# A change to a kernel

A Trainium2 kernel in raw Bass. Each change is traced through the code before it is run; then its result is given, and at the end why.

## The inputs

From the reference program:

~~~python
kernel_name = 'mk_recurrent_d1_jaxref_r8_0afde5'
~~~

The reference program's inputs, by name, type and shape:

~~~text
L0_attn_x: float32 [32, 256, 128]
L0_attn_ln1_w: float32 [128]
L0_attn_ln1_b: float32 [128]
L0_attn_ln2_w: float32 [128]
L0_attn_ln2_b: float32 [128]
L0_attn_time_decay: float32 [128]
L0_attn_time_first: float32 [128]
L0_attn_tmk: float32 [128]
L0_attn_tmv: float32 [128]
L0_attn_tmr: float32 [128]
L0_attn_att_kw: float32 [128, 128]
L0_attn_att_vw: float32 [128, 128]
L0_attn_att_rw: float32 [128, 128]
L0_attn_att_ow: float32 [128, 128]
L0_attn_f_tmk: float32 [128]
L0_attn_f_tmr: float32 [128]
L0_attn_f_kw: float32 [512, 128]
L0_attn_f_rw: float32 [128, 128]
L0_attn_f_vw: float32 [128, 512]
L0_ffn_gate_w: float32 [8, 128]
L0_ffn_shared_gate: float32 [256, 128]
L0_ffn_shared_up: float32 [256, 128]
L0_ffn_shared_down: float32 [128, 256]
L0_ffn_r_gate: float32 [8, 256, 128]
L0_ffn_r_up: float32 [8, 256, 128]
L0_ffn_r_down: float32 [8, 128, 256]
~~~

## The kernel

This version passes the check below. Parts that the changes do not touch are left out, as marked.

~~~python
import concourse.bass as bass
from concourse import mybir
from contextlib import ExitStack
BATCH, SEQ, CH = 32, 256, 128
TOKENS = BATCH * SEQ
P = 128
CHUNK = 512
BPC = CHUNK // SEQ
TPC = CHUNK // P
CHUNKS = TOKENS // CHUNK
TILES = TOKENS // P
FFN = 512
FQ = FFN // P
EXPERTS = 8
EF = 256
EQ = EF // P
GROUP = 4
GT = GROUP * TPC
XTILES = TILES + EXPERTS - 1
XROW = CH + 4
EXW = 2 * EF + EQ * CH
NOWHERE = 1 << 20
EPS = 1e-5
NEG = -1e38
NXS, NEW, NXH, NHX, AHEAD = 12, 5, 8, 3, 4
(V_G1, V_B1, V_G2, V_B2, V_DECAY, V_FIRST, V_TMK, V_TMV, V_TMR, V_FTMK, V_FTMR, V_W) = range(12)
NVEC = 11
K_ID, K_TRI, K_ONE, K_E8, K_CAP, K_TILE, K_TOK = 0, 128, 256, 384, 392, 456, 536
NCST = K_TOK + TILES
EARLY, LATE = 14, 16
E_STEP = 6
def plan():
    steps = [[[] for _ in range(8)] for _ in range(CHUNKS + 2)]
    shared = [("S", m, q) for m in range(EARLY) for q in range(2)] + [("D", EARLY - 1, 0)]
    for k in range(8):
        steps[0][k].append(shared.pop(0))
    for i in range(1, E_STEP):
        for k in (0, 2, 4, 6):
            steps[i][k].append(shared.pop(0))
    steps[E_STEP][0] += shared
    slots = [("E", n) for n in range(-2, XTILES + 2)]
    steps[E_STEP][0] += slots[:2]
    slots = slots[2:]
    width = 9
    for n, slot in enumerate(slots):
        place = n * 8 * width // len(slots)
        steps[E_STEP + place // 8][place % 8].append(slot)
    late = [("S", m, q) for m in range(EARLY, LATE) for q in range(2)] + [("D", LATE - 1, 0)]
    for k, item in zip((0, 1, 2, 3, 4), late):
        steps[CHUNKS][k].append(item)
    for c in range(6):
        steps[CHUNKS - 1][c + 2].append(("Z", c))
    for c in range(6, CHUNKS - 3):
        steps[CHUNKS][c - 6].append(("Z", c))
    for c in range(CHUNKS - 3, CHUNKS + 1):
        steps[CHUNKS + 1][0].append(("Z", c))
    return steps
PLAN = plan()
def program(nc, x, vecs, cst, att_w, f_kw, f_vw, gate_w, sh_up, sh_dn, ex_w, out):
    f32, i32 = mybir.dt.float32, mybir.dt.int32
    ALU, ACT, AX = mybir.AluOpType, mybir.ActivationFunctionType, mybir.AxisListType
    xs_dram = nc.dram_tensor("tokens_by_expert", [XTILES * P, XROW], f32, kind="Internal").ap()
    routed_dram = nc.dram_tensor("routed_out", [TOKENS, CH], f32, kind="Internal").ap()
    ctx = ExitStack()
    with ctx:
        def sb(name, width, dt=f32):
            return ctx.enter_context(nc.sbuf_tensor(name, [P, width], dt))
        def sem(name):
            return ctx.enter_context(nc.semaphore(name))
        def bank(name):
            return ctx.enter_context(nc.psum_tensor(name, [P, CHUNK], f32))
        XN = sb("xn", TILES * XROW)
        XT = sb("xt", TOKENS)
        VEC = sb("vectors", 12)
        CST = sb("consts", NCST)
        ATT = sb("att", 5 * CH)
        FKW = sb("fkw", FFN)
        FVW = sb("fvw", FQ * CH)
        GW = sb("gw", EXPERTS)
        SUP = sb("sup", 2 * EF)
        SDN = sb("sdn", EQ * CH)
        PAD = sb("pad_row", XROW)
        R2 = sb("r2", TILES)
        POS = sb("pos", TILES, i32)
        ET = sb("expert_of_tile", 80, i32)
        NH = sb("minus_half", TILES)
        XI = [sb(f"xi{u}", CHUNK) for u in range(4)]
        BS = [sb(f"bs{u}", TPC * 6) for u in range(2)]
        MV = sb("mv", TILES * 2)
        NM, VE, RS, NB, V2 = (sb(n, TILES) for n in ("nm", "ve", "rs", "nb", "v2"))
        MX, POSF = sb("mx", TILES), sb("posf", TILES)
        RT = sb("rt", 8 * EXPERTS)
        Z1, D1 = sb("z1", CHUNK), sb("d1", CHUNK)
        H1 = sb("h1", BPC * (SEQ + 1))
        XK, XV, XR = sb("xk", CHUNK), sb("xv", CHUNK), sb("xr", CHUNK)
        PP, E1, E2, EV = (sb(n, BPC * (SEQ + 1)) for n in ("pp", "e1", "e2", "ev"))
        BA = sb("bb_aa", 2 * BPC * (SEQ + 1))
        BB, AA = (BA[:, k * BPC * (SEQ + 1):(k + 1) * BPC * (SEQ + 1)] for k in range(2))
        DN, TV = sb("den_num", 2 * CHUNK), sb("tanh_d_and_value", 2 * CHUNK)
        (DEN, NUM), (TT, N2) = ((t[:, 0:CHUNK], t[:, CHUNK:2 * CHUNK]) for t in (DN, TV))
        DD, LQ = sb("dd", CHUNK), sb("lq", CHUNK)
        TR, RW = sb("tr", CHUNK), sb("rw", CHUNK)
        X2, Z2 = sb("x2", CHUNK), sb("z2", CHUNK)
# ... lines 104 to 106 left out
        TF, UU = sb("tf", CHUNK), D2
        RK = sb("rk", 2 * CHUNK)
        KK = sb("kk", FQ * CHUNK)
        CAND, OH, CUM = (KK[:, k * TILES * EXPERTS:(k + 1) * TILES * EXPERTS] for k in range(3))
        TG = [sb(f"tg{q}", CHUNK) for q in range(EQ)]
        HS = [sb(f"hs{u}", EQ * CHUNK) for u in range(2)]
        XS = [sb(f"xs{u}", XROW) for u in range(NXS)]
        EW = [sb(f"ew{u}", EXW) for u in range(NEW)]
        XH = [sb(f"xh{u}", P + CH) for u in range(NXH)]
        PX = [sb(f"px{u}", EF) for u in range(2)]
        HX = [sb(f"hx{u}", EF) for u in range(NHX)]
        RR = [EW[u][:, 0:CHUNK] for u in range(4)]
        BK, BV = bank("bank_k"), bank("bank_v")
        FA, FB = bank("bank_fa"), bank("bank_fb")
        FBA = (FB, FA)
        BO = bank("bank_out")
        RING = [bank(f"bank_ring{u}") for u in range(3)]
        GU, BX = RING[0:2], RING[2]
        s_w = sem("vectors_constants_router_loaded")
        s_wa = sem("attention_and_shared_weights_loaded")
        s_fill = sem("xs_dram_filled")
        s_pad = sem("pad_row_made")
# ... lines 129 to 135 left out
        s_xn, s_xnt, s_xt = sem("xn_made"), sem("xn_transposed"), sem("xt_made")
        s_v2, s_r2 = sem("xn_variance"), sem("r2")
        s_w0, s_w1 = sem("decay_exp"), sem("decay_negated")
        s_lg, s_rt, s_oh, s_rm = sem("logits"), sem("routing_chain"), sem("routing_side_chain"), sem("routing_prefix")
        s_sc = sem("scores_made")
        s_sct = [sem(f"rows_of_chunk{c}_scattered") for c in range(CHUNKS)]
        s_z1, s_z1t, s_h1, s_d1, s_mix = sem("z1"), sem("z1_transposed"), sem("h1"), sem("d1"), sem("mixed")
# ... lines 143 to 165 left out
        s_out = [sem(f"out_stored{u}") for u in range(4)]
        ident = CST[:, K_ID:K_ID + P]
        def vec(n):
            return VEC[:, n:n + 1]
        def tiles(ap):
            return ap.rearrange("p (j c) -> p j c", j=TPC)
        def batches(ap):
            return ap.rearrange("p (b t) -> p b t", b=BPC)
        def now(t):
            return t[:, :].rearrange("p (b t) -> p b t", b=BPC)[:, :, 1:SEQ + 1]
        def before(t):
            return t[:, :].rearrange("p (b t) -> p b t", b=BPC)[:, :, 0:SEQ]
        def per_tile(ap):
            return ap.unsqueeze(2).to_broadcast([P, TPC, CH])
        def part(t, c, w):
            return t[:, c * w:(c + 1) * w]
        rows_of_xn = XN[:, :].rearrange("p (n c) -> p n c", c=XROW)
        def xn(c):
            return rows_of_xn[:, c * TPC:(c + 1) * TPC, 0:CH]
        def xn_tile(t):
            return XN[:, t * XROW:t * XROW + CH]
        def stats(t, a, b):
            v = t[:, 2 * a:2 * b].rearrange("p (j s) -> p s j", s=2)
            return v[:, 0, :], v[:, 1, :]
        def rows(dram, c):
            return dram[c * CHUNK:(c + 1) * CHUNK, :].rearrange("(j p) c -> p j c", p=P)
        RT_CHOSEN = 4 * (CHUNKS // GROUP)
        RT_COUNTED = RT_CHOSEN + EXPERTS + 1
        RT_PLACED = RT_COUNTED + 12
        RT_DONE = RT_PLACED + 2
        def sent(n):
            return sum(1 for m in range(2, n) if m % NXH == n % NXH)
        def ring(k):
            return RING[k % 3]
# ... lines 200 to 205 left out
        def settle(eng):
            eng.sem_inc(s_settled, 1)
        @block.sync
        def _(sp):
            def load_x(c):
                if c >= 4:
                    sp.wait_ge(s_xn, c - 3)
                sp.dma_start(tiles(XI[c % 4][:, :]), rows(x, c)).then_inc(s_xi[c % 4], 16)
# ... lines 214 to 248 left out
            def load_final_routed(c):
                if c >= 4:
                    sp.wait_ge(s_fy, c - 3)
                sp.dma_start(tiles(RR[c % 4]), rows(routed_dram, c)).then_inc(s_fr_in[c % 4], 16)
            def store(c):
                sp.wait_ge(s_fo, c + 1)
                sp.dma_start(rows(out, c), xn(c)).then_inc(s_out[c % 4], 16)
# ... lines 256 to 272 left out
        def _(pe):
            def first_transpose(c):
                pe.wait_ge(s_xn, c + 1)
                if c >= 2:
                    pe.wait_ge(s_xt, c - 1)
                b = (BO, BV)[c % 2]
                for j in range(TPC):
                    last = nc.tensor.transpose(part(b, j, P), xn_tile(c * TPC + j), ident)
                last.then_inc(s_xnt, 1)
            def logits(c):
                pe.wait_ge(s_xt, c + 1)
                g = c // GROUP
                if c % GROUP == 0 and g > 1:
                    pe.wait_ge(s_rt, 4 * (g - 2) + 2)
                for j in range(TPC):
                    t = c * TPC + j
                    last = nc.tensor.matmul(part(FBA[g % 2], t % GT, EXPERTS), part(XT, t, P), GW[:, :],
                                            start=True, stop=True)
                last.then_inc(s_lg, 1)
            def routing_prefix():
                pe.wait_ge(s_rt, RT_COUNTED)
                nc.tensor.matmul(FB[:, 0:EXPERTS], CST[:, K_TRI:K_TRI + P], RT[:, 0:EXPERTS], start=True, stop=True)
                nc.tensor.matmul(FB[:, EXPERTS:2 * EXPERTS], CST[:, K_ONE:K_ONE + P], RT[:, 0:EXPERTS],
                                 start=True, stop=True).then_inc(s_rm, 1)
            def z1_transpose(c):
                pe.wait_ge(s_z1, c + 1)
                if c > 0:
                    pe.wait_ge(s_d, c)
                for j in range(TPC):
                    last = nc.tensor.transpose(part(BK, j, P), part(Z1, j, P), ident)
                last.then_inc(s_z1t, 1)
            def key_value(c):
                pe.wait_ge(s_mix, 3 * c + 1)
                nc.tensor.matmul(BK[:, :], part(ATT, 0, CH), XK[:, :], start=True, stop=True).then_inc(s_k, 1)
                pe.wait_ge(s_mix, 3 * c + 2)
                if c > 0:
                    pe.wait_ge(s_n2, c)
                else:
                    pe.wait_ge(s_xt, CHUNKS)
                nc.tensor.matmul(BV[:, :], part(ATT, 1, CH), XV[:, :], start=True, stop=True).then_inc(s_v, 1)
            def receptance(c):
                pe.wait_ge(s_mix, 3 * c + 3)
                if c > 1:
                    pe.wait_ge(s_rk, 4 * c - 5)
                elif c > 0:
                    pe.wait_ge(s_tr, c)
                else:
                    pe.wait_ge(s_rt, RT_CHOSEN - 2)
                nc.tensor.matmul(FA[:, :], part(ATT, 2, CH), XR[:, :], start=True, stop=True).then_inc(s_r, 1)
            def attention_out(c):
                pe.wait_ge(s_rw, c + 1)
                if c > 0:
                    pe.wait_ge(s_rk, 4 * c)
                else:
                    pe.wait_ge(s_rt, RT_DONE)
                for j in range(TPC):
                    last = nc.tensor.matmul(part(FB, j, CH), part(RW, j, P), part(ATT, 3, CH), start=True, stop=True)
                last.then_inc(s_att, 1)
# ... lines 331 to 340 left out
            def ffn_key(c, q):
# ... lines 342 to 344 left out
                elif q == 1:
                    pe.wait_ge(s_tf, c + 1)
                else:
                    pe.wait_ge(s_rk, 4 * c + q - 1)
                nc.tensor.matmul((FA, FB)[q % 2][:, :], part(FKW, q, P), XK2[:, :], start=True, stop=True)\
# ... lines 350 to 359 left out
            def shared_down(m):
# ... lines 361 to 366 left out
                last.then_inc(s_sd, 1)
            def shared_part(m, q):
                if q == 0:
                    if m == EARLY:
                        pe.wait_ge(s_hx, XTILES)
                        pe.wait_ge(s_xh, XTILES + 4)
                    if m > 1:
                        pe.wait_ge(s_sh, m - 1)
                    elif m == 0:
                        pe.wait_ge(s_xt, 1)
                else:
                    pe.wait_ge(s_tg, 2 * m + 1)
                nc.tensor.matmul(ring(5 * m + 3 * q)[:, :], part(SUP, q, P), part(XT, m, CHUNK), start=True, stop=True)\
                  .then_inc(s_sg, 1)
                if q == 1:
                    pe.wait_ge(s_hs, 2 * m + 1)
                elif m > 0:
                    pe.wait_ge(s_tg, 2 * m)
                nc.tensor.matmul(ring(5 * m + 3 * q + 1)[:, :], part(SUP, EQ + q, P), part(XT, m, CHUNK),
                                 start=True, stop=True).then_inc(s_su, 1)
                if q == 0 and m not in (0, EARLY):
                    shared_down(m - 1)
            def expert_slot(n):
                if n == -2:
                    pe.wait_ge(s_hs, 2 * EARLY)
                    pe.wait_ge(s_sh, EARLY)
                if 0 <= n < XTILES:
                    pe.wait_ge(s_xh, n + 1)
# ... lines 395 to 414 left out
                                                start=(q == 0), stop=(q == EQ - 1))
                    last.then_inc(s_dn, 1)
            def fill(i, k):
                for kind, n, q in [(item + (0,))[:3] for item in PLAN[i][k]]:
                    if kind == "S":
                        shared_part(n, q)
                    elif kind == "D":
                        shared_down(n)
                    elif kind == "E":
                        expert_slot(n)
            def step(i):
                C, P1 = 0 < i <= CHUNKS, i + 1 < CHUNKS
                if C:
                    attention_out(i - 1)
                if P1:
                    z1_transpose(i + 1)
                fill(i, 0)
                fill(i, 1)
                fill(i, 2)
                if i == 0:
                    routing_prefix()
                fill(i, 3)
                fill(i, 4)
                if C:
                    z2_transpose(i - 1)
                fill(i, 5)
                fill(i, 6)
                if C:
                    ffn_receptance(i - 1)
                fill(i, 7)
                if C:
                    ffn_key(i - 1, 0)
                    ffn_key(i - 1, 1)
                if P1:
                    key_value(i + 1)
                if C:
                    ffn_key(i - 1, 2)
                    ffn_key(i - 1, 3)
                if P1:
                    receptance(i + 1)
                if C:
                    ffn_value(i - 1)
            pe.wait_ge(s_w, 16 * 3)
            for c in range(CHUNKS):
                first_transpose(c)
                if c > 0:
                    logits(c - 1)
                if c == 9:
                    z1_transpose(0)
            logits(CHUNKS - 1)
            pe.wait_ge(s_wa, 16 * 5)
            pe.wait_ge(s_half, 1)
            key_value(0)
            receptance(0)
            for i in range(CHUNKS + 1):
                step(i)
        @block.scalar
        def _(act):
            for dst, src, s in ((VEC[:, 0:NVEC], vecs, s_w), (CST[:, :], cst, s_w), (GW[:, :], gate_w, s_w),
                                (ATT[:, :], att_w, s_wa), (SUP[:, :], sh_up, s_wa), (SDN[:, :], sh_dn, s_wa),
                                (FKW[:, :], f_kw, s_wa), (FVW[:, :], f_vw, s_wa)):
                act.dma_start(dst, src).then_inc(s, 16)
            def first_xn(c):
                act.wait_ge(s_nb, c + 1)
                for j in range(TPC):
                    t = c * TPC + j
                    last = nc.scalar.activation(xn_tile(t), part(XI[c % 4], j, P), ACT.Identity,
                                                bias=NB[:, t:t + 1], scale=RS[:, t:t + 1])
                last.then_inc(s_xn, 1)
            def first_xt(c):
                act.wait_ge(s_xnt, c + 1)
                nc.scalar.activation(part(XT, c, CHUNK), (BO, BV)[c % 2][:, :], ACT.Copy).then_inc(s_xt, 1)
            def second_rstd(a, b, n):
                act.wait_ge(s_v2, 3 * n + 3)
                nc.scalar.activation(R2[:, a:b], V2[:, a:b], ACT.Ln).then_inc(s_r2, 1)
                act.wait_ge(s_r2, 2 * n + 1)
                nc.scalar.activation(R2[:, a:b], R2[:, a:b], ACT.Exp, scale=-0.5).then_inc(s_r2, 1)
            def scores():
                act.wait_ge(s_rt, RT_CHOSEN - 3)
                act.wait_ge(s_tok, 1)
                nc.scalar.activation(rows_of_xn[:, :, CH + 1], MX[:, :], ACT.Sigmoid).then_inc(s_sc, 1)
            def make_h1(c):
                act.wait_ge(s_z1t, c + 1)
                if c > 0:
                    act.wait_ge(s_mix, 3 * c)
                nc.scalar.activation(now(H1), batches(BK[:, :]), ACT.Identity, bias=vec(V_B1), scale=vec(V_G1))\
                  .then_inc(s_h1, 1)
            def decays(c):
                act.wait_ge(s_b, c + 1)
                nc.scalar.activation(now(E2), now(E2), ACT.Exp).then_inc(s_e2, 1)
                act.wait_ge(s_a, c + 1)
                nc.scalar.activation(now(E1), now(E1), ACT.Exp).then_inc(s_e1, 1)
            def tanh_d(c):
                act.wait_ge(s_d, c + 1)
                if c > 0:
                    act.wait_ge(s_num, c)
                nc.scalar.activation(TT, DD[:, :], ACT.Tanh, scale=0.5).then_inc(s_tt, 1)
            def receptance(c):
                act.wait_ge(s_r, c + 1)
                if c > 0:
                    act.wait_ge(s_tn, c)
                nc.scalar.activation(TR[:, :], FA[:, :], ACT.Tanh, scale=0.5).then_inc(s_tr, 1)
            def inverse_of_den(c):
                act.wait_ge(s_num, c + 1)
                if c > 0:
                    act.wait_ge(s_rw, c)
                nc.scalar.activation(LQ[:, :], DEN, ACT.Ln, bias=CST[:, K_ONE:K_ONE + 1]).then_inc(s_lq, 1)
                act.wait_ge(s_lq, c + 1)
                nc.scalar.activation(LQ[:, :], LQ[:, :], ACT.Exp, scale=-1.0).then_inc(s_iq, 1)
            def make_z2(c):
                act.wait_ge(s_nb2, c + 1)
                if c > 0:
                    act.wait_ge(s_z2t, c)
                for j in range(TPC):
                    nc.scalar.activation(part(Z2, j, P), part(X2, j, P), ACT.Identity,
                                         bias=SM2[:, 2 * TPC + j:2 * TPC + j + 1],
                                         scale=SM2[:, TPC + j:TPC + j + 1]).then_inc(s_z2, 1)
            def make_h2(c):
                act.wait_ge(s_z2t, c + 1)
                if c > 0:
                    act.wait_ge(s_mix2, 2 * c)
                nc.scalar.activation(now(H2), batches(FB[:, :]), ACT.Identity, bias=vec(V_B2), scale=vec(V_G2))\
                  .then_inc(s_h2, 1)
            def ffn_tanh(c):
                act.wait_ge(s_fr, c + 1)
                if c > 0:
                    act.wait_ge(s_u, c)
                nc.scalar.activation(TF[:, :], FB[:, :], ACT.Tanh, scale=0.5).then_inc(s_tf, 1)
            def ffn_relu(c, q):
                act.wait_ge(s_fk, 4 * c + q + 1)
# ... lines 545 to 554 left out
            def shared_out(m):
                act.wait_ge(s_sd, m + 1)
                nc.scalar.activation(part(XT, m, CHUNK), ring(5 * (m + 1) + 2)[:, :], ACT.Copy).then_inc(s_sh, 1)
            def shared_part(m, q):
                act.wait_ge(s_sg, 2 * m + q + 1)
                if m > 0:
                    act.wait_ge(s_hs, 2 * m + q - 1)
                nc.scalar.activation(TG[q][:, :], ring(5 * m + 3 * q)[:, :], ACT.Silu).then_inc(s_tg, 1)
                if q == 0 and m not in (0, EARLY):
                    shared_out(m - 1)
            def scale_rows(n):
                act.wait_ge(s_xs[n % NXS], 16 * (n // NXS + 1))
                xs = XS[n % NXS]
                nc.scalar.activation(xs[:, 0:CH], xs[:, 0:CH], ACT.Identity, scale=xs[:, CH + 1:CH + 2])\
                  .then_inc(s_xsc, 1)
            def expert_slot(n):
                if n == -2:
                    for t in range(3):
                        scale_rows(t)
                a = 0 if n + 2 < XTILES else P
                b = P + CH if n >= 2 else P
                transposed(act, n + 2)
                if n >= 2:
                    act.wait_ge(s_gu, n - 1)
                if n >= 2 + NXH:
                    act.wait_ge(s_yo[n % NXH], 16 * sent(n))
                nc.scalar.activation(XH[n % NXH][:, a:b], BX[:, a:b], ACT.Copy).then_inc(s_xh, 1)
                if 0 <= n < XTILES:
                    act.wait_ge(s_gu, n + 1)
                    nc.scalar.activation(PX[n % 2][:, :], GU[n % 2][:, 0:EF], ACT.Silu).then_inc(s_px, 1)
                if 3 <= n + 4 < XTILES:
                    scale_rows(n + 4)
            def final_part(c):
                if c < CHUNKS:
                    act.wait_ge(s_fy, c + 1)
                    nc.scalar.activation(part(XT, c, CHUNK), part(XT, c, CHUNK), ACT.Silu).then_inc(s_fw, 1)
            def fill(i, k):
                for kind, n, q in [(item + (0,))[:3] for item in PLAN[i][k]]:
                    if kind == "S":
                        shared_part(n, q)
                    elif kind == "D":
                        shared_out(n)
                    elif kind == "E":
                        expert_slot(n)
                    elif kind == "Z":
                        final_part(n)
            def step(i):
                C, T, P1 = 0 < i <= CHUNKS, i < CHUNKS, i + 1 < CHUNKS
                fill(i, 0)
                if P1:
                    make_h1(i + 1)
                if T:
                    tanh_d(i)
                fill(i, 1)
                if C:
                    make_z2(i - 1)
                fill(i, 2)
                fill(i, 3)
                if T:
                    receptance(i)
                fill(i, 4)
                if C:
                    make_h2(i - 1)
                fill(i, 5)
                fill(i, 6)
                if C:
                    ffn_tanh(i - 1)
                fill(i, 7)
                if T:
                    nc.scalar.preload_act_table_set("natural_log_exp_and_others")
                if C:
                    ffn_relu(i - 1, 0)
                    ffn_relu(i - 1, 1)
                    ffn_square(i - 1, 0)
                if T:
                    inverse_of_den(i)
                if C:
                    ffn_relu(i - 1, 2)
                    ffn_relu(i - 1, 3)
                    ffn_square(i - 1, 2)
                if P1:
                    decays(i + 1)
                if T:
                    nc.scalar.preload_act_table_set("silu_and_others")
            nc.scalar.preload_act_table_set("natural_log_exp_and_others")
            act.wait_ge(s_w, 16 * 3)
            nc.scalar.activation(vec(V_W), vec(V_DECAY), ACT.Exp).then_inc(s_w0, 1)
            for c in range(CHUNKS):
                first_xn(c)
                if c > 0:
                    first_xt(c - 1)
                if c == 5:
                    second_rstd(0, GT, 0)
                    act.wait_ge(s_wa, 16 * 5)
                    nc.scalar.activation(part(ATT, 3, CH), part(ATT, 3, CH), ACT.Copy, scale=0.5).then_inc(s_half, 1)
                if c == 10:
                    act.wait_ge(s_init, 3)
                    make_h1(0)
            first_xt(CHUNKS - 1)
            second_rstd(GT, TILES, 1)
            decays(0)
            scores()
            nc.scalar.preload_act_table_set("silu_and_others")
            for i in range(CHUNKS + 2):
                step(i)
        @block.gpsimd
        def _(pool):
            nc.gpsimd.memset(PAD[:, :], 0.0).then_inc(s_pad, 1)
            pool.wait_ge(s_pad, 1)
            nc.gpsimd.memset(PAD[:, CH:CH + 1].bitcast(i32), NOWHERE).then_inc(s_pad, 1)
            nc.gpsimd.memset(NH[:, :], -0.5).then_inc(s_init, 1)
            nc.gpsimd.memset(PP[:, :], NEG).then_inc(s_init, 1)
            for t in (H1, H2, E1, E2, EV, BA):
                last = nc.gpsimd.memset(t[:, :], 0.0)
            last.then_inc(s_init, 1)
            nc.gpsimd.memset(rows_of_xn[:, :, CH:XROW], 0.0).then_inc(s_init, 1)
            pool.wait_ge(s_init, 4)
            def token_numbers():
                pool.wait_ge(s_w, 16 * 3)
                nc.gpsimd.tensor_copy(rows_of_xn[:, :, CH].bitcast(i32), CST[:, K_TOK:K_TOK + TILES]).then_inc(s_tok, 1)
            def first(c):
                a, b = c * TPC, (c + 1) * TPC
                mean, var = stats(MV, a, b)
                pool.wait_ge(s_mv, TPC * (c + 1))
                settle(pool)
                nc.gpsimd.tensor_scalar(VE[:, a:b], var, EPS, None, ALU.add).then_inc(s_ve, 1)
                nc.gpsimd.tensor_scalar(NM[:, a:b], mean, -1.0, None, ALU.mult).then_inc(s_nm, 1)
                pool.wait_ge(s_ve, c + 1)
                nc.gpsimd.tensor_tensor(RS[:, a:b], VE[:, a:b], NH[:, 0:TPC], ALU.pow).then_inc(s_rs, 1)
                pool.wait_ge(s_nm, c + 1)
                pool.wait_ge(s_rs, c + 1)
                nc.gpsimd.tensor_tensor(NB[:, a:b], NM[:, a:b], RS[:, a:b], ALU.mult).then_inc(s_nb, 1)
            def second_variance(a, b, n):
                mean, var = stats(MV, a, b)
                nc.gpsimd.tensor_tensor(V2[:, a:b], RS[:, a:b], var, ALU.mult).then_inc(s_v2, 1)
                pool.wait_ge(s_v2, 3 * n + 1)
                nc.gpsimd.tensor_tensor(V2[:, a:b], V2[:, a:b], RS[:, a:b], ALU.mult).then_inc(s_v2, 1)
                pool.wait_ge(s_v2, 3 * n + 2)
                nc.gpsimd.tensor_scalar(V2[:, a:b], V2[:, a:b], EPS, None, ALU.add).then_inc(s_v2, 1)
            def make_d1(c):
                pool.wait_ge(s_h1, c + 1)
                if c > 0:
                    pool.wait_ge(s_mix, 3 * c)
                nc.gpsimd.tensor_tensor(batches(D1[:, :]), now(H1), before(H1), ALU.subtract).then_inc(s_d1, 1)
            def rstd_of_x2(c):
                mean, var = stats(MV2, 0, TPC)
                pool.wait_ge(s_mv2, TPC * (c + 1))
                if c > 0:
                    pool.wait_ge(s_z2, TPC * c)
                settle(pool)
                nc.gpsimd.tensor_scalar(SM2[:, 0:TPC], var, EPS, None, ALU.add).then_inc(s_sm2, 1)
                nc.gpsimd.tensor_scalar(SM2[:, 2 * TPC:3 * TPC], mean, -1.0, None, ALU.mult).then_inc(s_nm2, 1)
                pool.wait_ge(s_sm2, c + 1)
                nc.gpsimd.tensor_tensor(SM2[:, TPC:2 * TPC], SM2[:, 0:TPC], NH[:, 0:TPC], ALU.pow).then_inc(s_rs2, 1)
                pool.wait_ge(s_nm2, c + 1)
                pool.wait_ge(s_rs2, c + 1)
                nc.gpsimd.tensor_tensor(SM2[:, 2 * TPC:3 * TPC], SM2[:, 2 * TPC:3 * TPC], SM2[:, TPC:2 * TPC],
                                        ALU.mult).then_inc(s_nb2, 1)
            def make_rw(c):
                pool.wait_ge(s_tn, c + 1)
                pool.wait_ge(s_iq, c + 1)
                if c > 0:
                    pool.wait_ge(s_att, c)
                nc.gpsimd.tensor_tensor(RW[:, :], NUM, LQ[:, :], ALU.mult).then_inc(s_rw, 1)
            def scatter_rows(t):
                settle(pool)
                nc.gpsimd.indirect_dma_start(
                    xs_dram, bass.IndirectOffsetOnAxis(ap=POS[:, t:t + 1], axis=0),
                    XN[:, t * XROW:(t + 1) * XROW], None).then_inc(s_sct[t // TPC], 16)
            def expert_slot(n):
                if n >= 2:
                    pool.wait_ge(s_xh, n + 3)
                    settle(pool)
                    nc.gpsimd.indirect_dma_start(
                        routed_dram, bass.IndirectOffsetOnAxis(ap=XS[(n - 2) % NXS][:, CH:CH + 1].bitcast(i32), axis=0),
                        XH[n % NXH][:, P:P + CH], None,
                        bounds_check=TOKENS - 1, oob_is_err=False).then_inc(s_yo[n % NXH], 16)
            def fill(i, k):
                for kind, n, q in [(item + (0,))[:3] for item in PLAN[i][k]]:
                    if kind == "E":
                        expert_slot(n)
            sending = iter(range(TILES))
            def scatter(count):
                for _, t in zip(range(count), sending):
                    scatter_rows(t)
            def step(i):
                C, T, P1 = 0 < i <= CHUNKS, i < CHUNKS, i + 1 < CHUNKS
                if C:
                    rstd_of_x2(i - 1)
                if P1:
                    make_d1(i + 1)
                for k in range(4):
                    fill(i, k)
                if 0 < i < E_STEP:
                    scatter(12)
                for k in range(4, 8):
                    fill(i, k)
                if i == 0:
                    pool.wait_ge(s_fill, 16)
                    pool.wait_ge(s_rt, RT_PLACED)
                    pool.wait_ge(s_sc, 1)
                    pool.wait_ge(s_tok, 1)
                    scatter(4)
                if T:
                    make_rw(i)
            token_numbers()
            for c in range(CHUNKS):
                first(c)
                if c == 3:
                    second_variance(0, GT, 0)
            second_variance(GT, TILES, 1)
            make_d1(0)
            for i in range(CHUNKS + 2):
                step(i)
        @block.vector
        def _(dve):
            def first_stats(c):
                dve.wait_ge(s_xi[c % 4], 16 * (c // 4 + 1))
                if c > 1:
                    dve.wait_ge(s_mv, TPC * (c - 1))
                for j in range(TPC):
                    nc.vector.bn_stats(part(BS[c % 2], j, 6), part(XI[c % 4], j, P)).then_inc(s_bn, 1)
            def first_aggregate(c):
                dve.wait_ge(s_bn, TPC * c + TPC)
                settle(dve)
                for j in range(TPC):
                    nc.vector.bn_aggr(part(MV, c * TPC + j, 2), part(BS[c % 2], j, 6)).then_inc(s_mv, 1)
            done = [0]
            def link(ins):
                done[0] += 1
                ins.then_inc(s_rt, 1)
                dve.wait_ge(s_rt, done[0])
            E, J = EXPERTS, TILES
# ... lines 788 to 792 left out
            def routing_choice(g):
                a, b = g * GT, (g + 1) * GT
                lg = part(FBA[g % 2], 0, GT * E).rearrange("p (j e) -> p j e", e=E)
                cand = part(CAND, g, GT * E).rearrange("p (j e) -> p j e", e=E)
                oh_je = OH[:, :].rearrange("p (e j) -> p j e", e=E)[:, a:b, :]
                dve.wait_ge(s_lg, GROUP * (g + 1))
                link(nc.vector.tensor_reduce(MX[:, a:b], lg, AX.X, ALU.max))
                link(nc.vector.tensor_tensor(cand, lg, MX[:, a:b].unsqueeze(2).to_broadcast([P, GT, E]), ALU.is_equal))
                link(nc.vector.tensor_tensor(cand, cand, CST[:, K_E8:K_E8 + E].unsqueeze(1).to_broadcast([P, GT, E]),
                                             ALU.mult))
                link(nc.vector.tensor_reduce(POSF[:, a:b], cand, AX.X, ALU.max))
                nc.vector.tensor_tensor(oh_je, cand, POSF[:, a:b].unsqueeze(2).to_broadcast([P, GT, E]), ALU.is_equal)\
                  .then_inc(s_oh, 1)
            def routing_counts():
                dve.wait_ge(s_oh, CHUNKS // GROUP)
                for e in range(E):
                    link(nc.vector.tensor_tensor_scan(cum[:, e, :], CST[:, K_ONE:K_ONE + J], oh[:, e, :], 0.0,
                                                      ALU.mult, ALU.add))
                link(nc.vector.tensor_copy(tot, cum[:, :, J - 1]))
            def routing_starts():
                dve.wait_ge(s_rm, 1)
                link(nc.vector.tensor_copy(before_me, FB[:, 0:E]))
                link(nc.vector.tensor_copy(counts, FB[:, E:2 * E]))
                link(nc.vector.tensor_tensor(cmp, counts.unsqueeze(2).to_broadcast([P, E, J]),
                                             CST[:, K_CAP:K_CAP + J].unsqueeze(1).to_broadcast([P, E, J]), ALU.is_gt))
                link(nc.vector.tensor_reduce(tiles_of, cmp, AX.X, ALU.add))
                link(nc.vector.tensor_tensor_scan(upto, CST[:, K_ONE:K_ONE + E], tiles_of, 0.0, ALU.mult, ALU.add))
                link(nc.vector.tensor_tensor(base, upto, tiles_of, ALU.subtract))
                link(nc.vector.tensor_scalar(base, base, float(P), -1.0, ALU.mult, ALU.add))
                link(nc.vector.tensor_tensor(base, base, before_me, ALU.add))
            def routing_rows():
                link(nc.vector.tensor_tensor(cum, cum, base.unsqueeze(2).to_broadcast([P, E, J]), ALU.add))
                link(nc.vector.tensor_tensor(cum, cum, oh, ALU.mult))
                link(nc.vector.tensor_reduce(POSF[:, :], CUM[:, :].rearrange("p (e j) -> p j e", e=E), AX.X, ALU.add))
                link(nc.vector.tensor_copy(POS[:, :], POSF[:, :]))
                X = 72
                last = CAND[0:1, 0:X * (E - 1)].rearrange("p (n e) -> p n e", e=E - 1)
                link(nc.vector.tensor_tensor(last, CST[0:1, K_TILE:K_TILE + X].unsqueeze(2).to_broadcast([1, X, E - 1]),
                                             upto[0:1, 0:E - 1].unsqueeze(1).to_broadcast([1, X, E - 1]), ALU.is_ge))
                nc.vector.tensor_reduce(CUM[0:1, 0:X], last, AX.X, ALU.add).then_inc(s_oh, 1)
                dve.wait_ge(s_oh, CHUNKS // GROUP + 1)
                link(nc.vector.tensor_copy(ET[0:1, 0:X], CUM[0:1, 0:X]))
            def make_z1(c):
                dve.wait_ge(s_r2, 2 if c < GROUP else 4)
                dve.wait_ge(s_xn, c + 1)
                if c > 0:
                    dve.wait_ge(s_z1t, c)
                nc.vector.tensor_tensor(tiles(Z1[:, :]), xn(c), per_tile(part(R2, c, TPC)), ALU.mult)\
                  .then_inc(s_z1, 1)
            def time_mixes(c):
                dve.wait_ge(s_d1, c + 1)
                if c > 0:
                    dve.wait_ge(s_r, c)
                for dst, m in ((XK, V_TMK), (XV, V_TMV), (XR, V_TMR)):
                    nc.vector.scalar_tensor_tensor(batches(dst[:, :]), batches(D1[:, :]), vec(m), before(H1),
                                                   ALU.mult, ALU.add).then_inc(s_mix, 1)
            def running_max(c):
                dve.wait_ge(s_k, c + 1)
                for b in range(BPC):
                    o = b * (SEQ + 1) + 1
                    nc.vector.tensor_tensor_scan(PP[:, o:o + SEQ], vec(V_W).to_broadcast([P, SEQ]),
                                                 part(BK, b, SEQ), NEG, ALU.add, ALU.max).then_inc(s_pp, 1)
            def differences(c):
                dve.wait_ge(s_pp, 2 * c + 2)
                if c > 0:
                    dve.wait_ge(s_aa, c)
                nc.vector.tensor_tensor(now(E2), batches(BK[:, :]), now(PP), ALU.subtract).then_inc(s_b, 1)
                nc.vector.scalar_tensor_tensor(now(E1), before(PP), vec(V_W), now(PP), ALU.add, ALU.subtract)\
                  .then_inc(s_a, 1)
                if c > 0:
                    dve.wait_ge(s_tt, c)
                nc.vector.scalar_tensor_tensor(batches(DD[:, :]), before(PP), vec(V_FIRST), batches(BK[:, :]),
                                               ALU.subtract, ALU.subtract).then_inc(s_d, 1)
            def wkv_b(c):
                dve.wait_ge(s_e2, c + 1)
                dve.wait_ge(s_v, c + 1)
                nc.vector.tensor_tensor(now(EV), now(E2), batches(BV[:, :]), ALU.mult).then_inc(s_ev, 1)
                dve.wait_ge(s_e1, c + 1)
                nc.vector.tensor_tensor_scan(BB, E1[:, :], E2[:, :], 0.0, ALU.mult, ALU.add).then_inc(s_bb, 1)
            def wkv_a(c):
                dve.wait_ge(s_ev, c + 1)
                nc.vector.tensor_tensor_scan(AA, E1[:, :], EV[:, :], 0.0, ALU.mult, ALU.add).then_inc(s_aa, 1)
                dve.wait_ge(s_tt, c + 1)
                nc.vector.scalar_tensor_tensor(N2, TT, 1.0, BV[:, :], ALU.subtract, ALU.mult).then_inc(s_n2, 1)
            def den_and_num(c):
                dve.wait_ge(s_bb, c + 1)
                dve.wait_ge(s_aa, c + 1)
                if c > 0:
                    dve.wait_ge(s_rw, c)
                dn = DN[:, :].rearrange("p (k b t) -> p k b t", k=2, b=BPC)
                ba = BA[:, :].rearrange("p (k b t) -> p k b t", k=2, b=BPC)[:, :, :, 0:SEQ]
                tt = batches(TT).unsqueeze(1).to_broadcast([P, 2, BPC, SEQ])
                nc.vector.scalar_tensor_tensor(dn, tt, 1.0, ba, ALU.add, ALU.mult).then_inc(s_w1b, 1)
                dve.wait_ge(s_w1b, c + 1)
                dve.wait_ge(s_n2, c + 1)
                nc.vector.tensor_tensor(DN[:, :], DN[:, :], TV[:, :], ALU.subtract).then_inc(s_num, 1)
# ... lines 889 to 893 left out
            def make_x2(c):
                dve.wait_ge(s_att, c + 1)
                if c > 0:
                    dve.wait_ge(s_s, c)
                    dve.wait_ge(s_z2, TPC * c)
                nc.vector.tensor_tensor(tiles(X2[:, :]), tiles(FB[:, :]), xn(c), ALU.add).then_inc(s_x2, 1)
                dve.wait_ge(s_x2, c + 1)
                for j in range(TPC):
                    nc.vector.bn_stats(part(BS2, j, 6), part(X2, j, P)).then_inc(s_bn2, 1)
                dve.wait_ge(s_bn2, TPC * c + TPC)
                settle(dve)
                for j in range(TPC):
                    nc.vector.bn_aggr(part(MV2, j, 2), part(BS2, j, 6)).then_inc(s_mv2, 1)
            def channel_mixes(c):
                dve.wait_ge(s_h2, c + 1)
                if c > 0:
                    dve.wait_ge(s_mix2, 2 * c)
                    dve.wait_ge(s_fk, 4 * c)
                nc.vector.tensor_tensor(batches(D2[:, :]), now(H2), before(H2), ALU.subtract).then_inc(s_d2, 1)
                dve.wait_ge(s_d2, c + 1)
                for dst, m in ((XR2, V_FTMR), (XK2, V_FTMK)):
                    nc.vector.scalar_tensor_tensor(batches(dst[:, :]), batches(D2[:, :]), vec(m), before(H2),
                                                   ALU.mult, ALU.add).then_inc(s_mix2, 1)
# ... lines 917 to 922 left out
            def make_s(c):
# ... lines 924 to 928 left out
                nc.vector.scalar_tensor_tensor(xn(c), tiles(UU[:, :]), 0.5, tiles(X2[:, :]), ALU.mult, ALU.add)\
                  .then_inc(s_s, 1)
            def shared_part(m, q):
                dve.wait_ge(s_tg, 2 * m + q + 1)
                dve.wait_ge(s_su, 2 * m + q + 1)
                if q == 0 and m > 1:
                    dve.wait_ge(s_sd, m - 1)
                nc.vector.tensor_tensor(part(HS[m % 2], q, CHUNK), TG[q][:, :], ring(5 * m + 3 * q + 1)[:, :], ALU.mult)\
                  .then_inc(s_hs, 1)
            def expert_slot(n):
                if 0 <= n < XTILES:
                    dve.wait_ge(s_px, n + 1)
                    if n >= NHX:
                        dve.wait_ge(s_dn, n - NHX + 1)
                    nc.vector.tensor_tensor(HX[n % NHX][:, :], PX[n % 2][:, :], GU[n % 2][:, EF:2 * EF], ALU.mult)\
                      .then_inc(s_hx, 1)
# ... lines 945 to 959 left out
            def fill(i, k):
                for kind, n, q in [(item + (0,))[:3] for item in PLAN[i][k]]:
                    if kind == "S":
                        shared_part(n, q)
                    elif kind == "E":
                        expert_slot(n)
                    elif kind == "Z":
                        final_part(n)
            def step(i):
                C, T, P1 = 0 < i <= CHUNKS, i < CHUNKS, i + 1 < CHUNKS
                if C:
                    make_x2(i - 1)
                fill(i, 0)
                if i == 0:
                    routing_counts()
                if T:
                    wkv_b(i)
                fill(i, 1)
                if T:
                    wkv_a(i)
                fill(i, 2)
                if i == 0:
                    routing_starts()
                if T:
                    den_and_num(i)
                fill(i, 3)
                if P1:
                    time_mixes(i + 1)
                if i == 0:
                    routing_rows()
                fill(i, 4)
                if C:
                    channel_mixes(i - 1)
                fill(i, 5)
                if T:
                    make_tn(i)
                fill(i, 6)
                if i + 2 < CHUNKS:
                    make_z1(i + 2)
                fill(i, 7)
                if C:
                    ffn_square(i - 1, 1)
                if P1:
                    running_max(i + 1)
                if C:
                    ffn_square(i - 1, 3)
                if P1:
                    differences(i + 1)
                if C:
                    make_s(i - 1)
            for c in range(CHUNKS):
                first_stats(c)
                if c > 0:
                    first_aggregate(c - 1)
                if c == 1:
                    dve.wait_ge(s_w, 16 * 3)
                    dve.wait_ge(s_w0, 1)
                    nc.vector.tensor_scalar(vec(V_W), vec(V_W), -1.0, None, ALU.mult).then_inc(s_w1, 1)
                    dve.wait_ge(s_w1, 1)
                    dve.wait_ge(s_init, 3)
                if c in (7, 11):
                    routing_choice((c - 7) // GROUP)
                if c == 9:
                    make_z1(0)
            first_aggregate(CHUNKS - 1)
            time_mixes(0)
            routing_choice(2)
            routing_choice(3)
            running_max(0)
            differences(0)
            make_z1(1)
            for i in range(CHUNKS + 2):
                step(i)
def constants():
    import numpy as np
    c = np.zeros((P, NCST), np.float32)
    p = np.arange(P)
    c[:, K_ID:K_ID + P] = np.eye(P)
    c[:, K_TRI:K_TRI + P] = p[:, None] < p[None, :]
    c[:, K_ONE:K_ONE + P] = 1.0
    c[:, K_E8:K_E8 + EXPERTS] = EXPERTS - np.arange(EXPERTS)
    c[:, K_CAP:K_CAP + TILES] = P * np.arange(TILES)
    c[:, K_TILE:K_TILE + 80] = np.arange(80)
    c[:, K_TOK:K_TOK + TILES] = P * np.arange(TILES)[None, :] + p[:, None]
    return c
def kernel(**inputs):
    import numpy as np
# ... lines 1047 to 1069 left out
    args = {k: nc.dram_tensor(k, v.shape, mybir.dt.from_np(v.dtype), kind="ExternalInput").ap()
            for k, v in arrays.items()}
    args["out"] = nc.dram_tensor("out", (TOKENS, CH), mybir.dt.float32, kind="ExternalOutput").ap()
    program(nc, **args)
    r = run_bass_kernel_spmd(nc, [arrays], core_ids=[0])
    return r.results[0]["out"].reshape(BATCH, SEQ, CH)
~~~

## The check

Each version is built for the chip and then run in the instruction-level simulator with its race detector on. The run must end, and the outputs must be finite and agree with the reference within bounds. A version can fail by a data race, a semaphore race, a deadlock, NaN or inf, wrong values, a read of memory that it has not written, or a refusal by the build. The simulator fills memory that was never written with NaN and refuses most reads of bytes that still belong to an earlier tile.

## Change 1, to the kernel above

~~~diff
--- before.py
+++ after.py
@@ -27,16 +27,19 @@
 NVEC = 11
 K_ID, K_TRI, K_ONE, K_E8, K_CAP, K_TILE, K_TOK = 0, 128, 256, 384, 392, 456, 536
 NCST = K_TOK + TILES
-EARLY, LATE = 14, 16
-E_STEP = 6
+EARLY = 16
+E_STEP = 5
+IN_FIRST = 14
 def plan():
+    first = [[] for _ in range(CHUNKS)]
     steps = [[[] for _ in range(8)] for _ in range(CHUNKS + 2)]
-    shared = [("S", m, q) for m in range(EARLY) for q in range(2)] + [("D", EARLY - 1, 0)]
-    for k in range(8):
-        steps[0][k].append(shared.pop(0))
-    for i in range(1, E_STEP):
+    shared = [("S", m, q) for m in range(CHUNKS) for q in range(2)] + [("D", CHUNKS - 1)]
+    for c in range(CHUNKS - IN_FIRST, CHUNKS):
+        first[c].append(shared.pop(0))
+    for i in range(E_STEP):
         for k in (0, 2, 4, 6):
-            steps[i][k].append(shared.pop(0))
+            if shared:
+                steps[i][k].append(shared.pop(0))
     steps[E_STEP][0] += shared
     slots = [("E", n) for n in range(-2, XTILES + 2)]
     steps[E_STEP][0] += slots[:2]
@@ -45,17 +48,12 @@
     for n, slot in enumerate(slots):
         place = n * 8 * width // len(slots)
         steps[E_STEP + place // 8][place % 8].append(slot)
-    late = [("S", m, q) for m in range(EARLY, LATE) for q in range(2)] + [("D", LATE - 1, 0)]
-    for k, item in zip((0, 1, 2, 3, 4), late):
-        steps[CHUNKS][k].append(item)
-    for c in range(6):
-        steps[CHUNKS - 1][c + 2].append(("Z", c))
-    for c in range(6, CHUNKS - 3):
-        steps[CHUNKS][c - 6].append(("Z", c))
+    for c in range(CHUNKS - 3):
+        steps[CHUNKS - 2 + (c + 3) // 8][(c + 3) % 8].append(("Z", c))
     for c in range(CHUNKS - 3, CHUNKS + 1):
         steps[CHUNKS + 1][0].append(("Z", c))
-    return steps
-PLAN = plan()
+    return first, steps
+FIRST, PLAN = plan()
 def program(nc, x, vecs, cst, att_w, f_kw, f_vw, gate_w, sh_up, sh_dn, ex_w, out):
     f32, i32 = mybir.dt.float32, mybir.dt.int32
     ALU, ACT, AX = mybir.AluOpType, mybir.ActivationFunctionType, mybir.AxisListType
@@ -88,7 +86,7 @@
         BS = [sb(f"bs{u}", TPC * 6) for u in range(2)]
         MV = sb("mv", TILES * 2)
         NM, VE, RS, NB, V2 = (sb(n, TILES) for n in ("nm", "ve", "rs", "nb", "v2"))
-        MX, POSF = sb("mx", TILES), sb("posf", TILES)
+        MX, POSF, SC = sb("mx", TILES), sb("posf", TILES), sb("sc", TILES)
         RT = sb("rt", 8 * EXPERTS)
         Z1, D1 = sb("z1", CHUNK), sb("d1", CHUNK)
         H1 = sb("h1", BPC * (SEQ + 1))
@@ -424,6 +422,8 @@
                         expert_slot(n)
             def step(i):
                 C, P1 = 0 < i <= CHUNKS, i + 1 < CHUNKS
+                if i == 0:
+                    routing_prefix()
                 if C:
                     attention_out(i - 1)
                 if P1:
@@ -431,8 +431,6 @@
                 fill(i, 0)
                 fill(i, 1)
                 fill(i, 2)
-                if i == 0:
-                    routing_prefix()
                 fill(i, 3)
                 fill(i, 4)
                 if C:
@@ -459,10 +457,13 @@
                 first_transpose(c)
                 if c > 0:
                     logits(c - 1)
+                if c == CHUNKS - IN_FIRST:
+                    pe.wait_ge(s_wa, 16 * 5)
+                for _, m, q in FIRST[c]:
+                    shared_part(m, q)
                 if c == 9:
                     z1_transpose(0)
             logits(CHUNKS - 1)
-            pe.wait_ge(s_wa, 16 * 5)
             pe.wait_ge(s_half, 1)
             key_value(0)
             receptance(0)
@@ -484,15 +485,19 @@
             def first_xt(c):
                 act.wait_ge(s_xnt, c + 1)
                 nc.scalar.activation(part(XT, c, CHUNK), (BO, BV)[c % 2][:, :], ACT.Copy).then_inc(s_xt, 1)
-            def second_rstd(a, b, n):
-                act.wait_ge(s_v2, 3 * n + 3)
+            def second_rstd(a, b):
+                act.wait_ge(s_v2, 6)
                 nc.scalar.activation(R2[:, a:b], V2[:, a:b], ACT.Ln).then_inc(s_r2, 1)
-                act.wait_ge(s_r2, 2 * n + 1)
+                act.wait_ge(s_r2, 2)
                 nc.scalar.activation(R2[:, a:b], R2[:, a:b], ACT.Exp, scale=-0.5).then_inc(s_r2, 1)
             def scores():
                 act.wait_ge(s_rt, RT_CHOSEN - 3)
                 act.wait_ge(s_tok, 1)
-                nc.scalar.activation(rows_of_xn[:, :, CH + 1], MX[:, :], ACT.Sigmoid).then_inc(s_sc, 1)
+                nc.scalar.activation(SC[:, :], MX[:, :], ACT.Exp, scale=-1.0).then_inc(s_sc, 1)
+                act.wait_ge(s_sc, 1)
+                nc.scalar.activation(SC[:, :], SC[:, :], ACT.Ln, bias=CST[:, K_ONE:K_ONE + 1]).then_inc(s_sc, 1)
+                act.wait_ge(s_sc, 2)
+                nc.scalar.activation(rows_of_xn[:, :, CH + 1], SC[:, :], ACT.Exp, scale=-1.0).then_inc(s_sc, 1)
             def make_h1(c):
                 act.wait_ge(s_z1t, c + 1)
                 if c > 0:
@@ -639,21 +644,24 @@
             nc.scalar.preload_act_table_set("natural_log_exp_and_others")
             act.wait_ge(s_w, 16 * 3)
             nc.scalar.activation(vec(V_W), vec(V_DECAY), ACT.Exp).then_inc(s_w0, 1)
+            nc.scalar.preload_act_table_set("silu_and_others")
             for c in range(CHUNKS):
                 first_xn(c)
                 if c > 0:
                     first_xt(c - 1)
+                for _, m, q in FIRST[c]:
+                    shared_part(m, q)
                 if c == 5:
-                    second_rstd(0, GT, 0)
                     act.wait_ge(s_wa, 16 * 5)
                     nc.scalar.activation(part(ATT, 3, CH), part(ATT, 3, CH), ACT.Copy, scale=0.5).then_inc(s_half, 1)
                 if c == 10:
                     act.wait_ge(s_init, 3)
                     make_h1(0)
             first_xt(CHUNKS - 1)
-            second_rstd(GT, TILES, 1)
+            nc.scalar.preload_act_table_set("natural_log_exp_and_others")
+            second_rstd(TPC, TILES)
+            scores()
             decays(0)
-            scores()
             nc.scalar.preload_act_table_set("silu_and_others")
             for i in range(CHUNKS + 2):
                 step(i)
@@ -691,6 +699,9 @@
                 nc.gpsimd.tensor_tensor(V2[:, a:b], V2[:, a:b], RS[:, a:b], ALU.mult).then_inc(s_v2, 1)
                 pool.wait_ge(s_v2, 3 * n + 2)
                 nc.gpsimd.tensor_scalar(V2[:, a:b], V2[:, a:b], EPS, None, ALU.add).then_inc(s_v2, 1)
+            def second_rstd(a, b):
+                pool.wait_ge(s_v2, 3)
+                nc.gpsimd.tensor_tensor(R2[:, a:b], V2[:, a:b], NH[:, a:b], ALU.pow).then_inc(s_r2, 1)
             def make_d1(c):
                 pool.wait_ge(s_h1, c + 1)
                 if c > 0:
@@ -746,13 +757,13 @@
                 for k in range(4):
                     fill(i, k)
                 if 0 < i < E_STEP:
-                    scatter(12)
+                    scatter(15)
                 for k in range(4, 8):
                     fill(i, k)
                 if i == 0:
                     pool.wait_ge(s_fill, 16)
                     pool.wait_ge(s_rt, RT_PLACED)
-                    pool.wait_ge(s_sc, 1)
+                    pool.wait_ge(s_sc, 3)
                     pool.wait_ge(s_tok, 1)
                     scatter(4)
                 if T:
@@ -761,8 +772,9 @@
             for c in range(CHUNKS):
                 first(c)
                 if c == 3:
-                    second_variance(0, GT, 0)
-            second_variance(GT, TILES, 1)
+                    second_variance(0, TPC, 0)
+                    second_rstd(0, TPC)
+            second_variance(TPC, TILES, 1)
             make_d1(0)
             for i in range(CHUNKS + 2):
                 step(i)
@@ -833,7 +845,7 @@
                 dve.wait_ge(s_oh, CHUNKS // GROUP + 1)
                 link(nc.vector.tensor_copy(ET[0:1, 0:X], CUM[0:1, 0:X]))
             def make_z1(c):
-                dve.wait_ge(s_r2, 2 if c < GROUP else 4)
+                dve.wait_ge(s_r2, 1 if c == 0 else 3)
                 dve.wait_ge(s_xn, c + 1)
                 if c > 0:
                     dve.wait_ge(s_z1t, c)
@@ -971,22 +983,20 @@
                     make_x2(i - 1)
                 fill(i, 0)
                 if i == 0:
-                    routing_counts()
+                    routing_starts()
                 if T:
                     wkv_b(i)
+                if i == 0:
+                    routing_rows()
                 fill(i, 1)
                 if T:
                     wkv_a(i)
                 fill(i, 2)
-                if i == 0:
-                    routing_starts()
                 if T:
                     den_and_num(i)
                 fill(i, 3)
                 if P1:
                     time_mixes(i + 1)
-                if i == 0:
-                    routing_rows()
                 fill(i, 4)
                 if C:
                     channel_mixes(i - 1)
@@ -1011,6 +1021,8 @@
                 first_stats(c)
                 if c > 0:
                     first_aggregate(c - 1)
+                for _, m, q in FIRST[c]:
+                    shared_part(m, q)
                 if c == 1:
                     dve.wait_ge(s_w, 16 * 3)
                     dve.wait_ge(s_w0, 1)
@@ -1025,6 +1037,7 @@
             time_mixes(0)
             routing_choice(2)
             routing_choice(3)
+            routing_counts()
             running_max(0)
             differences(0)
             make_z1(1)
~~~

### Trace

Step 1. Hunks in order, no judgement.
- `plan()`: `EARLY = 16`, `E_STEP = 5`, `IN_FIRST = 14`. A new list `FIRST` puts shared-expert items into the prologue loop, and the Z items move to steps 14, 15 and 17.
- Buffers: `SC` is added, 64 fp32 per partition (256 bytes).
- PE: `routing_prefix` moves to the head of step 0. The `s_wa` wait moves to c == 2, and `shared_part` runs in the prologue on RING banks, `s_sg`, `s_su`, `s_sd`.
- ACT: `second_rstd` covers tiles 4 to 63 only. `scores` becomes Exp, Ln, Exp through `SC`, with `s_sc` reaching 3. Two table preloads are added, and `shared_part` enters the prologue.
- Pool: a new `second_rstd` uses pow into `R2`. There are scatter counts of 15, a wait `s_sc` 3, and different variance ranges.
- DVE: `make_z1` waits change. `routing_counts`, `routing_starts` and `routing_rows` move earlier, and `shared_part` enters the prologue after `first_aggregate(c - 1)`.

Step 2. The plan by hand. `shared` holds 16·2 + 1 = 33 items. `FIRST[2]` = S(0,0), `FIRST[3]` = S(0,1), `FIRST[4]` = S(1,0), up to `FIRST[15]` = S(6,1): 14 items, each a 3-tuple, so `for _, m, q` unpacks. The remaining 19 fill steps 0 to 4 at four per step, with the last place empty by `if shared`. The two-element `("D", 15)` is padded in `fill`. Slots: 73 after the first two, and place runs 0 to 71, so steps 5 to 13. Z 0 to 4 land in step 14 k 3 to 7, Z 5 to 12 in step 15, and Z 13 to 16 in step 17. Every index is below 18.

Step 3. Do the prologue shared matmuls find their operands? `pe.wait_ge(s_wa, 16 * 5)` at c == 2 covers all five loads on `s_wa`, SUP and SDN among them. S(0,0) reads XT chunk 0, and `logits(c - 1)` has waited for `s_xt` 2 by then. RING banks are not named by `first_transpose` (BO, BV), `logits` (FB, FA) or `z1_transpose` (BK). Operands and banks are in order.

Step 4. Can the four engines advance through c = 2, now that DVE waits inside its own loop? The chain on DVE, in order:
- c = 0: `first_stats(0)`.
- c = 1: `first_stats(1)`, `first_aggregate(0)`, bringing `s_mv` to 4, then the V_W work.
- c = 2: `first_stats(2)`, `first_aggregate(1)`, bringing `s_mv` to 8, then `shared_part(0, 0)`, which begins `dve.wait_ge(s_tg, 2 * m + q + 1)`, that is `s_tg` ≥ 1.
- Only at c = 3 does `first_aggregate(2)` run and bring `s_mv` to 12.

Step 5. Who raises `s_tg` to 1? Only ACT's `shared_part`, at `.then_inc(s_tg, 1)` after the Silu. On ACT its first call is for `FIRST[2]`, after `first_xn(2)` and `first_xt(1)` in the same trip. ACT's stream is in order, so `first_xn(2)` must pass first. It begins `act.wait_ge(s_nb, c + 1)`, that is `s_nb` ≥ 3.

Step 6. Who raises `s_nb` to 3? Pool's `first(2)`, once per call. It begins `pool.wait_ge(s_mv, TPC * (c + 1))`, that is `s_mv` ≥ 12. The only increments of `s_mv` are the four `bn_aggr` in each `first_aggregate`. With calls 0 and 1 done the value is 8, and call 2 sits behind DVE's wait for `s_tg`.

Step 7. Is there another way out? ACT's Silu also needs `s_sg` 1 from PE. PE reaches S(0,0) only after `first_transpose(2)`, which waits `s_xn` 3, again from `first_xn(2)`. So PE is behind the same point. The circle closes: DVE waits for ACT (`s_tg` 1), ACT for Pool (`s_nb` 3), Pool for DVE (`s_mv` 12). No DMA feeds any of these semaphores. The engines run their own instruction streams and meet only through semaphores, as the Trainium skill states in its architecture overview, so nothing breaks the circle.

Step 8. Was the skew by one trip harmless before? The old DVE prologue waited on ACT or PE only with slack. `routing_choice(0)` at c = 7 needs `s_lg` 4, so XT chunk 3. `make_z1(0)` at c = 9 needs `s_r2` 2 (ACT trip 5) and `s_xn` 1. None needed `first_xn(c)` at DVE's own trip c. The new wait does.

Step 9. The remaining places, briefly.
- `s_r2`: Pool gives 1 for tiles 0 to 3. ACT waits `s_v2` 6, so Ln gives 2 and Exp gives 3. `make_z1` waits of 1 and 3 match. Pool's `wait_ge(s_v2, 3)` covers V2, and NH was memset behind `s_init` 4.
- `scores`: `SC` is written before it is read, with waits 1 and 2 between. exp(−ln(1 + exp(−x))) is the sigmoid, and Pool waits for 3.
- `routing_prefix` waits `RT_COUNTED` = 16 + 9 = 25. `routing_counts` now gives that before step 0, and starts plus rows still add 8 + 4 = 12 up to `RT_PLACED`.
- Scatter: 4 + 4·15 = 64 rows over steps 0 to 4, before slots begin at step 5.
- `expert_slot(-2)` on PE: `s_hs` 32 and `s_sh` 16 are both reached by step 4.
- `final_part`, `shared_down`, `load_rows` and others are left out and not judged.

Step 10. Weighing. The circle in steps 4 to 7 rests wholly on printed lines, is met in trip 2 of the prologue and holds on every schedule, because each edge is stream order or a semaphore count. No output is reached before it. The forecast is a deadlock, with DVE stopped on `s_tg` ≥ 1, ACT on `s_nb` ≥ 3 and Pool on `s_mv` ≥ 12.

Verdict before the run: it deadlocks (chance of passing: 3 in 100).

### Result

The version deadlocked.

~~~text
DeadlockException: Deadlock detected!
simulate(): machine quiescent with 17 timeline(s) still parked — deadlock:
  core 0 I-1554: parked on SemWait { wait: SyncWait { sync_type: semaphore, id: 118, ant_name: Some("xn_made"), wait_mode: sem_ge_imm, wait_value: Some(3), wait_reg: None }, receive_overhead_ns: 12 }
  core 0 I-3900: parked on SemWait { wait: SyncWait { sync_type: semaphore, id: 117, ant_name: Some("x_minus_mean_rstd"), wait_mode: sem_ge_imm, wait_value: Some(3), wait_reg: None }, receive_overhead_ns: 8 }
  core 0 I-5552: parked on SemWait { wait: SyncWait { sync_type: semaphore, id: 113, ant_name: Some("x_stats"), wait_mode: sem_ge_imm, wait_value: Some(12), wait_reg: None }, receive_overhead_ns: 8 }
[cut]
~~~

## Trying a fix

Steps 4 to 7 found this circle. I-1554 waits `xn_made` 3, I-3900 `x_minus_mean_rstd` 3 and I-5552 `x_stats` 12; the message is cut after these. A repair must run DVE's prologue `shared_part` one trip later, behind its chunk's `first_aggregate`; only DVE's list is misplaced.

~~~diff
--- before.py
+++ after.py
@@ -1022,6 +1022,6 @@
                 if c > 0:
                     first_aggregate(c - 1)
-                for _, m, q in FIRST[c]:
-                    shared_part(m, q)
+                    for _, m, q in FIRST[c - 1]:
+                        shared_part(m, q)
                 if c == 1:
                     dve.wait_ge(s_w, 16 * 3)
@@ -1035,4 +1035,6 @@
                     make_z1(0)
             first_aggregate(CHUNKS - 1)
+            for _, m, q in FIRST[CHUNKS - 1]:
+                shared_part(m, q)
             time_mixes(0)
             routing_choice(2)
~~~

At trip 3 `s_mv` reaches 12 before DVE waits for `s_tg` 1, and the same holds at each later trip. PE and ACT need `s_hs` only for earlier items, which DVE now reaches in time. The list is indented under `c > 0`, so `FIRST[-1]` is never taken, and `FIRST[15]` follows the loop. What remains is a fault hidden behind the first, in the mixed increments of `s_r2` or in left-out lines; that is judged less likely than a pass. Chance of passing: 80 in 100.

The patched version passed the check.

The pass confirms that the patch cures the fault; the patched version was not run on a chip. Against the "must run" before the patch, the delay by one trip is not the only repair: issuing `first_aggregate(c)` ahead of `shared_part` in the same trip would also free `s_mv`. The forecast's claim about `s_hs` rests in part on a guess at the left-out lines of `shared_down`. The prologue shared work stays in place; DVE takes each item one trip later.

## Why change 1 failed

The rule comes from the code and from the Trainium skill's architecture overview: each engine runs its own stream in order, joined to the others only by semaphores. A wait therefore must not stand ahead of an instruction on which the awaited increment depends. Before the change, DVE's prologue waited in trip c only for work that needed aggregates already issued. A chip (not run) would hang too, since every edge is stream order or a semaphore count.

The trace in hindsight. The forecast was right. Steps 4 to 6 decided it and hold, and step 7 closed the way out through PE. Step 9 misnames a unit: its "64 rows" are 64 calls of `scatter_rows`, each sending the 128 rows of one tile. It also lists `final_part` as left out, though ACT's version is printed and only DVE's is not. It set these functions aside, and the verdict of a deadlock rested nothing on them. Its verdicts on `s_r2`, `SC`, the routing counts and the scatter total are consistent with the pass of the patched version, which moves only DVE's prologue calls of `shared_part`.

To carry over. When work that waits on another engine is moved into a software-pipelined prologue, take the first trip that carries it and list what the waiting engine has already issued. Then follow the awaited semaphore back through each engine's stream, to see whether it needs something the waiting engine issues only behind that wait, later in the same trip or in a later one.
